# A change to a kernel

A Trainium2 kernel in raw Bass. Each change is traced through the code before it is run; then its result is given, and at the end why.

## The inputs

The reference program's inputs, by name, type and shape:

~~~text
x: float32 [1, 64, 128]
ctx_1024: float32 [1, 6272, 128]
L0_xattn_in_proj_weight: float32 [384, 128]
L0_xattn_in_proj_bias: float32 [384]
L0_xattn_out_proj_weight: float32 [128, 128]
L0_xattn_out_proj_bias: float32 [128]
L0_xattn_lambda_q1: float32 [4]
L0_xattn_lambda_k1: float32 [4]
L0_xattn_lambda_q2: float32 [4]
L0_xattn_lambda_k2: float32 [4]
L0_attn_w_q: float32 [128, 128]
L0_attn_w_k: float32 [128, 128]
L0_attn_w_v: float32 [128, 128]
L0_attn_w_o: float32 [128, 128]
L0_attn_rel_bias_table: float32 [32, 16]
L0_ffn_rw1: float32 [128, 512]
L0_ffn_rb1: float32 [512]
L0_ffn_rw2: float32 [512, 8]
L0_ffn_rb2: float32 [8]
L0_ffn_ew1: float32 [8, 128, 512]
L0_ffn_eb1: float32 [8, 512]
L0_ffn_ew2: float32 [8, 512, 128]
L0_ffn_eb2: float32 [8, 128]
~~~

## The kernel

This version passes the check below. Parts that the changes do not touch are left out, as marked.

~~~python
from contextlib import ExitStack
import numpy as np
import concourse.bass as bass
from concourse import mybir
F32 = mybir.dt.float32
F16 = mybir.dt.float16
U32 = mybir.dt.uint32
ALU = mybir.AluOpType
ACT = mybir.ActivationFunctionType
AX = mybir.AxisListType
P = 128
T = 64
S = 6272
D = 128
H = 16
HD = D // H
SUB = HD // 2
GROUPS = H // 2
GD = 2 * HD
BLK = 32
STK = 4 * GD
VW = HD + 1
KT = S // P
CHUNKS = 7
CK = S // CHUNKS
U = 2 * CHUNKS
UK = S // U
SCALE_IN = 16.0
MSCALE = SCALE_IN * SCALE_IN
MPAIR = float(np.array([MSCALE, MSCALE], np.float16).view(np.float32)[0])
EPS = 1e-5
LAMBDA_INIT = 0.8 - 0.6
E = 8
FH = 512
FC = FH // P
WSCALE = 16.0
N1 = FH + E * FH
N2 = E * FC * D
STAGE = 1024
N_BIAS = 6 * P
HALFROWS = 64
KROWS = 4 * HD
ROW0 = 32
MAX_ROW = (0, 96)
PAIRS = 13
NT = 4
COLS = 2 * T
RING = 3
PROBS = 8
KBUF = 3
CAUGHT_UP = 2
BIAS_AT = 4
SUMS_AT_ROW = (1, 2, 3, 4, 5, 6)
SUMS_AT = (11,)
UNITS_AT = ((1, 1, 1, 1, 1, 1, 2, 1, 1, 2, 1, 1), (1,) * 12, (0,) * 12)
VALUES_AT = ((0, 0, 0, 0, 2, 2, 1, 1, 1, 1, 1, 0), (2, 0, 1, 1, 1, 1, 1, 1, 1, 1, 1, 0), (2, 0, 1, 1, 1, 1, 1, 1, 1, 1, 1, 0))
SPLIT1 = 4 * CK
PER_SLOT = 2 * PAIRS + 1
LAST_E = PER_SLOT * GROUPS - 1
RING_BANK = []
# ... lines 61 to 63 left out
ORDER = [(x.rstrip("0123456789"), int(x.lstrip("kvmqx") or 0)) for x in (
    "k0 k1 x k2 q0 k3 q1 k4 k5 k6 m0 k7 m1 k8 v0 m2 k9 m3 k10 v1 m4 k11 m5 k12 v2 m6 k13 m7 v3 "
    "m8 v4 m9 v5 m10 v6 m11 v7 m12 v8 m13 v9 m14 m15").split()]
UNITS = [x for x in ORDER if x[0] in "kv"]
FIRST_PASS1 = sum(1 for x in ORDER[:ORDER.index(("m", 1))] if x[0] in "kv")
UNIT_BANK = []
# ... lines 70 to 72 left out
WARM = 8
V_BLOCKS = 10
LATE_V = [(40, 4), (44, 4), (48, 1)]
IDLE = (7, 4, 6, 4, 7, 18, 2, 3)
A_COLS = dict(x=D, ident=P, bk=1, bq=GROUPS, maskq=4, wk=D, wv=D, wq=GROUPS * STK)
A_FIRST = A_COLS["x"] + A_COLS["ident"] + 1 + GROUPS + 4
B_COLS = dict(sel=2 * VW, vb=1, bo=D, lamq=2 * SUB, lamk=2 * SUB, wo=D, awq=D, awk=D, awv=D, awo=2 * D,
              maskk=H // 2, maskh=2, tri=E * E, flip=P, rw2=FC * E, ident2=T)
D_COLS = dict(table=H, onehot=2 * T - 1, spread=E * T, biases=N_BIAS, ones=P, rb2=E)
def offsets(cols):
    out, at = {}, 0
    for k, n in cols.items():
        out[k] = (at, at + n)
        at += n
    return out, at
A_AT, A_N = offsets(A_COLS)
B_AT, B_N = offsets(B_COLS)
D_AT, D_N = offsets(D_COLS)
def perceiver_layer(nc, a_in, ctx_in, b_in, w1_in, w2_in, d_in, bias_scratch, kparts_dram, out):
    with ExitStack() as ctx:
        def sb(name, shape, dt=F32):
            return ctx.enter_context(nc.sbuf_tensor(name, shape, dt))
        def sem(name):
            return ctx.enter_context(nc.semaphore(name))
# ... lines 97 to 100 left out
        bparts = sb("bparts", [P, N_BIAS], F16)
        spread16 = sb("spread16", [P, E * T], F16)
# ... lines 103 to 120 left out
        w2p = ctxT[:, 0:N2].bitcast(F16).rearrange("p (a n) -> p a n", a=2)
# ... lines 122 to 151 left out
        kbd = sb("kbd", [P, H // 2, T])
# ... lines 153 to 156 left out
        ssub = sb("ssub", [P, H // 2, T])
# ... lines 158 to 166 left out
        lg = sb("lg", [T, E])
        gt = sb("gt", [T, E, E])
        eq = sb("eq", [T, E, E])
        eqt = sb("eqt", [T, E, E])
        ahead = sb("ahead", [T, E, E])
        rank = sb("rank", [T, E])
        lmx = sb("lmx", [T, 1])
        lsub = sb("lsub", [T, E])
        lexp = sb("lexp", [T, E])
        sel2 = sb("sel2", [T, E])
        den = sb("den", [T, 1])
        rden = sb("rden", [T, 1])
        gdiag = sb("gdiag", [T, E, T])
        gall = ssub
        unscale = sb("unscale", [T, P])
        hs = kst[:, 0, 0:4 * 2 * 8 * T].rearrange("p (b m n) -> p b m n", b=4, m=2)
        gated = kbd
        ysum = sb("ysum", [P, 2, T])
        y = sb("y", [T, D])
        def a_(k):
            return wa[:, A_AT[k][0]:A_AT[k][1]]
        def b_(k, n=P):
            return wb[0:n, B_AT[k][0]:B_AT[k][1]]
        def d_(k, n):
            return wd[0:n, D_AT[k][0]:D_AT[k][1]]
        ident = a_("ident")
        p1 = ctx.enter_context(nc.psum_tensor("p1", [P, 2, 2, 512], F32))
        ring = ctx.enter_context(nc.psum_tensor("ring", [P, RING, 512], F32))
        acc = ctx.enter_context(nc.psum_tensor("acc", [P, 512], F32))
        sums_ps = acc[:, 0:2 * COLS].rearrange("p (s n) -> p s n", s=2)
        a_in_s = sem("a_loaded")
        b_in_s = sem("b_loaded")
        d_in_s = sem("d_loaded")
        w_in = [sem(f"weights_staged{n}") for n in range(2)]
        w_scaled = sem("weights_scaled")
        w_high = sem("weights_high_part")
        w_split = sem("weights_split")
        unscale_set = sem("unscale_set")
        table_in = sem("spare_set")
        warm_set = sem("warm_set")
        kst_set = [sem(f"keys_constant_rows{n}") for n in range(KBUF)]
        ctx_in_s = [sem(f"ctx_loaded{c}") for c in range(CHUNKS)]
        kst0_in = [sem(f"keys0_stacked{c}") for c in range(CHUNKS)]
        kst1_in = [sem(f"keys1_stacked{n}") for n in range(2)]
        kst_in = [sem(f"keys_stacked{n}") for n in range(KBUF)]
        k_out = [sem(f"keys_spread{n}") for n in range(2)]
        wv_in = sem("wv_loaded")
        wq_in = sem("wq_loaded")
        pick_done = sem("permutation_done")
        wqp_done = sem("wq_permuted")
# ... lines 217 to 281 left out
        attn2_done = sem("self_attn_done")
        proj2_ps = sem("self_attention_in_psum")
        x2_done = sem("x2_done")
        hr_ps = sem("router_hidden_in_psum")
        hr_done = sem("router_hidden_done")
        lg_ps = sem("router_logits_in_psum")
        gate_s = sem("gate_steps")
        lexp_done = sem("router_exp_done")
        he_ps = sem("expert_hidden_in_psum")
        hs_done = sem("expert_hidden_done")
        eo_ps = sem("expert_out_in_psum")
        hl_done = sem("expert_hidden_low_done")
        gdiag_done = sem("gates_spread")
        gall_ps = sem("gates_in_psum")
        gall_done = sem("gates_on_all_partitions")
        gated_done = sem("gated_done")
        ysum_done = sem("mixture_summed")
        y_ps = sem("mixture_in_psum")
        y_done = sem("y_done")
        out_done = sem("out_written")
        rel_ps = sem("rel_in_psum")
        rel_sb = sem("rel_in_sbuf")
        rel_out = sem("rel_in_dram")
        rel_in = sem("rel_spread")
        block = ctx.enter_context(nc.Block())
        def entry(g, p, s):
            return PER_SLOT * g + 1 + 2 * p + s + (p == PAIRS - 1 and g < GROUPS - 1)
        def row_entry(g):
            return PER_SLOT * g - 2 if g else 0
        def stacked(g):
            return 32 * (g // KBUF + (g % KBUF == 2))
        def tiles_of(p):
            return range(NT * p, min(NT * p + NT, KT))
        def bank(i):
            return p1[:, i // 2, i % 2, :] if i < 4 else ring[:, i - 4, :] if i < 7 else acc[:, :]
        def rows(s):
            return slice(ROW0 + KROWS * s, ROW0 + KROWS * s + KROWS)
        def tile(s):
            return slice(HALFROWS * s, HALFROWS * s + HALFROWS)
        def by_rows(ap):
            return ap.rearrange("p (c s d a) -> p s d c a", c=2, s=2, a=2)
        po = bank(7)[:, 2 * COLS:2 * COLS + H * VW].rearrange("p (h v) -> p h v", h=H)
        x1_ps = bank(0)[0:T, 0:D]
        x2_ps = bank(4)[0:T, 2 * D:3 * D]
        y_bank = bank(5)[0:T, D:2 * D]
        sc = bank(6).rearrange("p (h k) -> p h k", h=H // 2)
        def q_psum(g0, g1):
            return bank(7 if g0 else 0)[:, T * g0:T * g1].rearrange("p (g t) -> p g t", g=g1 - g0)
        SPLITS = [(p, n, min(n + STAGE, total)) for p, total in enumerate((N1, N2)) for n in range(0, total, STAGE)]
        ALL_READ = LAST_E + 1
        def unit_read(engine, i):
            kind, u = UNITS[i]
            if kind == "v":
                engine.wait_ge(v_read, u + 1)
            elif u % 2 == 0:
                engine.wait_ge(klo_even, u // 2 + 1)
            else:
                engine.wait_ge(k_read, u + 1)
        def bank_read(engine, b, n=len(UNITS)):
            used = [i for i in range(n) if UNIT_BANK[i] == b]
            if used:
                unit_read(engine, used[-1])
        def sums(pe, g):
            pe.wait_ge(acc_saved, g + 1)
            for h in range(2):
                i = 2 * g + h
                last = pe.matmul(po[:, i, :], accs[:, g, COLS * h:COLS * h + COLS],
                                 b_("sel")[:, VW * h:VW * h + VW], start=False, stop=True, skip_group_check=True)
            return last
        def mixture_bias(pe, out, k, n0, n, start=True):
            pe.matmul(out[:, n0:n0 + n], bparts[:, P * k:P * k + P], spread16[:, n0:n0 + n], start=start, stop=False,
                      skip_group_check=True)
        def keep_clock(pe, n):
            for _ in range(n):
                pe.matmul(bank(3)[:, 0:P], warm[:, 0:P], warm[:, 0:P], start=True, stop=True)
        def add_to_bank(pe, out, x):
            pe.matmul(out, ident[0:T, 0:T], x, start=True, stop=False, skip_group_check=True)
        def split_products(pe, out, w, x):
            for wn in range(2):
                for xn_ in range(2):
                    last = pe.matmul(out, w(wn), x(xn_), start=False, stop=True, skip_group_check=True)
            return last
        def tail_pe(pe):
            sums(pe, GROUPS - 1).then_inc(po_ps, 1)
            pe.wait_ge(xbo_done, 1)
# ... lines 367 to 372 left out
            pe.wait_ge(attnT_done, 1)
            pe.matmul(x1_ps, attnT[:, :], b_("wo"), start=False, stop=True, skip_group_check=True).then_inc(proj1_ps, 1)
            pe.wait_ge(ring_read, ALL_READ)
            pe.wait_ge(rel_in, 32)
# ... lines 377 to 379 left out
            pe.wait_ge(xn_done, 2)
            pe.transpose(bank(5)[:, 0:T], xn[:, :], ident[0:T, 0:T]).then_inc(xnT_ps, 1)
            keep_clock(pe, IDLE[3])
            pe.wait_ge(xnT_done, 2)
            pe.matmul(bank(4)[:, 0:T], b_("awq"), x1T[:, 0, :], start=True, stop=True)
            pe.matmul(bank(2)[:, 0:T], b_("awk"), x1T[:, 0, :], start=True, stop=True).then_inc(qk_ps, 1)
            pe.wait_ge(x1_done, 1)
            pe.matmul(bank(7)[:, 0:D], x1T[:, :, :].rearrange("p a t -> p (a t)"), b_("awv"),
# ... lines 388 to 391 left out
            pe.matmul(bank(6), qTs[:, :, :].rearrange("p a t -> p (a t)"), kbd[:, :, :].rearrange("p h k -> p (h k)"),
                      start=False, stop=True, skip_group_check=True).then_inc(sc_ps, 1)
            add_to_bank(pe, x2_ps, x1[:, :])
            keep_clock(pe, IDLE[5])
# ... lines 396 to 414 left out
            pe.transpose(bank(2)[:, 0:2 * T], rspread[:, :, :, :].rearrange("p m h v -> p (m h v)"),
                         ident).then_inc(recT_ps, 1)
            keep_clock(pe, IDLE[7])
            pe.wait_ge(attn2_done, 1)
            for half in range(2):
                last = pe.matmul(x2_ps, attn2[:, half, :], b_("awo")[:, D * half:D * half + D], start=False,
                                 stop=(half == 1), skip_group_check=True)
            last.then_inc(proj2_ps, 1)
            pe.wait_ge(biases_split, 1)
            mixture_bias(pe, bank(6), 4, 0, FC * T)
            for b in range(4):
                mixture_bias(pe, bank(b), b, 0, 8 * T)
            mixture_bias(pe, bank(7), 5, 0, E // 2 * T)
            mixture_bias(pe, bank(6), 5, E // 2 * T, E // 2 * T, start=False)
            pe.wait_ge(xn_done, 3)
            pe.transpose(bank(4)[:, 0:T], xn[:, :], ident[0:T, 0:T]).then_inc(xnT_ps, 1)
            pe.wait_ge(x2_done, 1)
            add_to_bank(pe, y_bank, x2[:, :])
            pe.wait_ge(w_split, len(SPLITS))
            pe.wait_ge(xnT_done, 4)
            for f in range(FC):
                last = split_products(pe, bank(6)[:, T * f:T * f + T],
                                      lambda n: w1p[:, n, P * f:P * f + P], lambda n: x2T[:, n, :])
            last.then_inc(hr_ps, 1)
            def expert_hidden(b):
                for n in range(8):
                    k = FH + (8 * b + n) * P
                    last = split_products(pe, bank(b)[:, T * n:T * n + T],
                                          lambda m: w1p[:, m, k:k + P], lambda m: x2T[:, m, :])
                last.then_inc(he_ps, 1)
            def expert_out(b):
                pe.wait_ge(hl_done, b + 1)
                for n in range(8):
                    e, f = 2 * b + n // FC, n % FC
                    k = (e * FC + f) * D
                    last = split_products(pe, bank(7 if e < E // 2 else 6)[:, T * e:T * e + T],
                                          lambda m: w2p[:, m, k:k + D], lambda m: hs[:, b, m, T * n:T * n + T])
                return last
            expert_hidden(0)
            pe.wait_ge(hr_done, 1)
            pe.matmul(bank(5)[0:T, 0:E], d_("ones", 1)[:, 0:T], d_("rb2", 1), start=False, stop=False,
                      skip_group_check=True)
            for f in range(FC):
                last = pe.matmul(bank(5)[0:T, 0:E], hr[:, f, :], b_("rw2")[:, E * f:E * f + E],
                                 start=False, stop=(f == FC - 1), skip_group_check=True)
            last.then_inc(lg_ps, 1)
            for b in range(1, 4):
                expert_hidden(b)
            expert_out(0)
            expert_out(1).then_inc(eo_ps, 1)
            pe.wait_ge(gdiag_done, 1)
            pe.wait_ge(unscale_set, 1)
            pe.matmul(bank(4), unscale[:, :], gdiag[:, :, :].rearrange("p e t -> p (e t)"), start=True,
                      stop=True).then_inc(gall_ps, 1)
            expert_out(2)
            expert_out(3).then_inc(eo_ps, 1)
            for half in range(2):
                pe.wait_ge(ysum_done, half + 1)
                last = pe.matmul(y_bank, ysum[:, half, :], ident, start=False, stop=(half == 1), skip_group_check=True)
            last.then_inc(y_ps, 1)
        def tail_act(act):
            act.wait_ge(ln_s, 4 + 1)
            nc.scalar.copy(x1[:, :], x1_ps).then_inc(x1_done, 1)
            act.wait_ge(qk_ps, 1)
            for half in range(2):
                nc.scalar.activation(qTs[:, half, :], bank(4)[:, 0:T], ACT.Copy,
                                     scale=b_("maskh")[:, half:half + 1]).then_inc(qT_done, 1)
            act.wait_ge(vbd_zero, 1)
            act.wait_ge(v_ps, 1)
            for h2 in range(2):
                r = T * h2
                nc.scalar.copy(vbd[r:r + T, :, HD * h2:HD * h2 + HD],
                               bank(7)[r:r + T, 0:D].rearrange("p (n h v) -> p n h v", h=2, v=HD)[:, :, h2, :]
                               ).then_inc(vbd_done, 1)
            for n in range(2):
                act.wait_ge(ssub_done, n + 1)
                nc.scalar.activation(sexp[:, 4 * n:4 * n + 4, :], ssub[:, 4 * n:4 * n + 4, :],
                                     ACT.Exp).then_inc(sexp_done, 1)
            act.wait_ge(pT_ps, 2)
            nc.scalar.copy(pT[:, 2:4, :, :].rearrange("p a b t -> p (a b t)"),
                           bank(7)[:, 0:2 * P]).then_inc(pT1_done, 1)
            act.wait_ge(recT_ps, 1)
            nc.scalar.copy(recT[:, :, :].rearrange("p a t -> p (a t)"), bank(2)[:, 0:2 * T]).then_inc(recT_done, 1)
            act.wait_ge(ln_s, 8 + 1)
            nc.scalar.copy(x2[:, :], x2_ps).then_inc(x2_done, 1)
            act.wait_ge(hr_ps, 1)
            nc.scalar.activation(hr[:, :, :].rearrange("p f t -> p (f t)"), bank(6)[:, 0:FC * T], ACT.Relu,
                                 scale=1.0 / WSCALE).then_inc(hr_done, 1)
            for b in range(4):
                act.wait_ge(he_ps, b + 1)
                nc.scalar.activation(hs[:, b, 0, :], bank(b), ACT.Relu).then_inc(hs_done, 1)
                if b == 1:
                    act.wait_ge(gate_s, 3)
                    nc.scalar.activation(lexp[:, :], lsub[:, :], ACT.Exp).then_inc(lexp_done, 1)
            act.wait_ge(gall_ps, 1)
            nc.scalar.copy(gall[:, :, :].rearrange("p e t -> p (e t)"), bank(4)).then_inc(gall_done, 1)
        def deviation(pool, n):
            pool.wait_ge(ln_s, 4 * n + 3)
            nc.gpsimd.tensor_tensor(rstd[:, :], veps[:, :], power[:, :], ALU.pow).then_inc(ln_s, 1)
        def layer_norm(dve, x_ps, x, x_done, n):
            nc.vector.bn_stats(stats[:, :], x_ps).then_inc(ln_s, 1)
            dve.wait_ge(ln_s, 4 * n + 1)
            nc.vector.bn_aggr(mv[:, :], stats[:, :]).then_inc(ln_s, 1)
            dve.wait_ge(ln_s, 4 * n + 2)
            nc.vector.tensor_scalar(veps[:, :], mv[:, 1:2], EPS, None, ALU.add).then_inc(ln_s, 1)
            dve.wait_ge(x_done, 1)
            dve.wait_ge(ln_s, 4 * n + 4)
            nc.vector.tensor_scalar(xn[:, :], x, mv[:, 0:1], rstd[:, 0:1],
                                    ALU.subtract, ALU.mult).then_inc(xn_done, 1)
        def tail_dve(dve):
            dve.wait_ge(po_ps, 1)
# ... lines 526 to 528 left out
            nc.vector.scalar_tensor_tensor(out=o2[:, :, :], in0=po[:, :, 0:HD], scalar=coef[:, 0:1],
                                           in1=rec[:, :].unsqueeze(2).to_broadcast([P, H, HD]),
                                           op0=ALU.mult, op1=ALU.mult).then_inc(attn_done, 1)
            dve.wait_ge(attnT_ps, 1)
            nc.vector.tensor_scalar(attnT[:, :], bank(5)[:, 0:T], vbt[:, 0:1], None, ALU.add).then_inc(attnT_done, 1)
            dve.wait_ge(proj1_ps, 1)
            layer_norm(dve, x1_ps, x1[:, :], x1_done, 1)
            dve.wait_ge(xnT_ps, 2)
            nc.vector.tensor_copy(x1T[:, :, :],
                                  bank(5)[:, 0:T].unsqueeze(1).to_broadcast([P, 2, T])).then_inc(xnT_done, 1)
            dve.wait_ge(qk_ps, 1)
            nc.vector.tensor_tensor(kbd[:, :, :], bank(2)[:, 0:T].unsqueeze(1).to_broadcast([P, H // 2, T]),
                                    b_("maskk").unsqueeze(2).to_broadcast([P, H // 2, T]), ALU.mult).then_inc(qk_done, 1)
            dve.wait_ge(sc_ps, 1)
            nc.vector.tensor_reduce(smx[:, :], sc, AX.X, ALU.max).then_inc(smx_done, 1)
            dve.wait_ge(smx_done, 1)
            for n in range(2):
# ... lines 546 to 549 left out
            for n in range(2):
                dve.wait_ge(sexp_done, n + 1)
                nc.vector.tensor_reduce(ssum[:, 4 * n:4 * n + 4], sexp[:, 4 * n:4 * n + 4, :], AX.X,
                                        ALU.add).then_inc(ssum_done, 1)
                if n == 0:
                    dve.wait_ge(pT_ps, 1)
# ... lines 556 to 561 left out
            nc.vector.tensor_copy(rspread[:, :, 0:2, :], rec2[:, :].rearrange("p (m h) -> p m h", h=2)
                                  .unsqueeze(3).to_broadcast([P, 4, 2, HD])).then_inc(rspread_done, 1)
            dve.wait_ge(pv_ps, 1)
            dve.wait_ge(recT_done, 1)
            nc.vector.tensor_tensor(attn2[:, :, :].rearrange("p a t -> p (a t)"), bank(4)[:, 0:2 * T],
                                    recT[:, :, :].rearrange("p a t -> p (a t)"), ALU.mult).then_inc(attn2_done, 1)
            dve.wait_ge(proj2_ps, 1)
            layer_norm(dve, x2_ps, x2[:, :], x2_done, 2)
# ... lines 570 to 573 left out
            def low_hidden(b):
                dve.wait_ge(hs_done, b + 1)
                nc.vector.scalar_tensor_tensor(out=hs[:, b, 1, :], in0=bank(b), scalar=0.0, in1=hs[:, b, 0, :],
                                               op0=ALU.max, op1=ALU.subtract).then_inc(hl_done, 1)
            dve.wait_ge(lg_ps, 1)
            nc.vector.tensor_copy(lg[:, :], bank(5)[0:T, 0:E]).then_inc(gate_s, 1)
            dve.wait_ge(gate_s, 1)
            nc.vector.tensor_reduce(lmx[:, :], lg[:, :], AX.X, ALU.max).then_inc(gate_s, 1)
            dve.wait_ge(gate_s, 2)
            nc.vector.tensor_scalar(lsub[:, :], lg[:, :], lmx[:, 0:1], None, ALU.subtract).then_inc(gate_s, 1)
            other = lg[:, :].unsqueeze(1).to_broadcast([T, E, E])
            own = lg[:, :].unsqueeze(2).to_broadcast([T, E, E])
# ... lines 586 to 588 left out
            nc.vector.tensor_tensor(eqt[:, :, :].rearrange("p a b -> p (a b)"), eq[:, :, :].rearrange("p a b -> p (a b)"),
                                    b_("tri", T), ALU.mult).then_inc(gate_s, 1)
            dve.wait_ge(gate_s, 6)
            nc.vector.tensor_tensor(ahead[:, :, :], gt[:, :, :], eqt[:, :, :], ALU.add).then_inc(gate_s, 1)
            dve.wait_ge(gate_s, 7)
            nc.vector.tensor_reduce(rank[:, :], ahead[:, :, :], AX.X, ALU.add).then_inc(gate_s, 1)
            low_hidden(0)
            dve.wait_ge(gate_s, 8)
            dve.wait_ge(lexp_done, 1)
            nc.vector.scalar_tensor_tensor(out=sel2[:, :], in0=rank[:, :], scalar=2.0, in1=lexp[:, :],
                                           op0=ALU.is_lt, op1=ALU.mult).then_inc(gate_s, 1)
            dve.wait_ge(gate_s, 9)
            nc.vector.tensor_reduce(den[:, :], sel2[:, :], AX.X, ALU.add).then_inc(gate_s, 1)
            dve.wait_ge(gate_s, 10)
            nc.vector.reciprocal(rden[:, :], den[:, :]).then_inc(gate_s, 1)
            low_hidden(1)
            dve.wait_ge(gate_s, 11)
            nc.vector.scalar_tensor_tensor(
                out=gdiag[:, :, :], in0=sel2[:, :].unsqueeze(2).to_broadcast([T, E, T]), scalar=rden[:, 0:1],
                in1=ident[0:T, 0:T].unsqueeze(1).to_broadcast([T, E, T]), op0=ALU.mult, op1=ALU.mult
            ).then_inc(gdiag_done, 1)
            for b in range(2, 4):
                low_hidden(b)
            dve.wait_ge(gall_done, 1)
            for n in range(2):
                half = slice(E // 2 * n, E // 2 * n + E // 2)
                dve.wait_ge(eo_ps, n + 1)
                nc.vector.tensor_tensor(gated[:, half, :].rearrange("p e t -> p (e t)"),
                                        bank(7 - n)[:, E // 2 * T * n:E // 2 * T * (n + 1)],
                                        gall[:, half, :].rearrange("p e t -> p (e t)"), ALU.mult).then_inc(gated_done, 1)
                dve.wait_ge(gated_done, n + 1)
                nc.vector.tensor_reduce(ysum[:, n, :], gated[:, half, :].rearrange("p e t -> p t e"), AX.X,
                                        ALU.add).then_inc(ysum_done, 1)
            dve.wait_ge(y_ps, 1)
            nc.vector.tensor_copy(y[:, :], y_bank).then_inc(y_done, 1)
        def load_context(engine, c):
            engine.dma_start(ctxT[:, CK * c:CK * c + CK], ctx_in[:, CK * c:CK * c + CK]).then_inc(ctx_in_s[c], 16)
        @block.sync
        def _(sp):
            def stack_part(g, a, k0, k1, keys, done):
                dst = kst[ROW0 + a:ROW0 + 2 * KROWS:2, g % KBUF, k0:k1]
                src = keys[GD * g:GD * g + GD, a, k0:k1].unsqueeze(1).to_broadcast([GD, 2, k1 - k0])
                sp.dma_start(dst, src).then_inc(done, 16)
            def spread_keys(n):
                k0, k1 = SPLIT1 * n, (SPLIT1, S)[n]
                sp.dma_start(kparts_dram[:, :, k0:k1], kparts[:, :, k0:k1]).then_inc(k_out[n], 16)
            A_WV, A_WQ = A_AT["wv"][0], A_AT["wq"][0]
# ... lines 636 to 669 left out
            for half in range(2):
                src = bass.AP(bias_scratch.tensor, bias_scratch.offset + half * (H // 2) * n,
                              [[1, T], [n, H // 2], [1, T]])
                sp.dma_start(relb[T * half:T * half + T, :, :], src).then_inc(rel_in, 16)
            sp.wait_ge(y_done, 1)
            sp.dma_start(out, y[:, :]).then_inc(out_done, 16)
            sp.wait_ge(out_done, 16)
        @block.gpsimd
        def _(pool):
            nc.gpsimd.memset(power[:, :], -0.5).then_inc(power_set, 1)
            nc.gpsimd.memset(negmax[:, :, :].rearrange("p a n -> p (a n)"), 0.0).then_inc(nm_zero, 1)
            nc.gpsimd.memset(kst[:, 1, :].bitcast(F32), MPAIR).then_inc(kst_set[1], 1)
            pool.wait_ge(power_set, 1)
            deviation(pool, 0)
            pool.wait_ge(wq_in, 16)
            for g in range(1, GROUPS):
                nc.gpsimd.tensor_copy(wqp[:, STK * g:STK * g + STK].rearrange("p (s d c a) -> p s d c a", s=2, c=2, a=2),
                                      by_rows(a_("wq")[:, STK * g:STK * g + STK])).then_inc(wqp_done, 1)
            for u in range(1, U, 2):
                n = u // 2
                k = slice(UK * u, UK * u + UK)
                pool.wait_ge(k_read, u + 1)
                nc.gpsimd.tensor_copy(kparts[:, 0, k], kf[:, n % 2, :]).then_inc(khi_odd, 1)
                pool.wait_ge(khi_odd, n + 1)
                nc.gpsimd.tensor_tensor(kparts[:, 1, k], kf[:, n % 2, :], kparts[:, 0, k],
                                        ALU.subtract).then_inc(klo_odd, 1)
            pool.wait_ge(q_part, 1)
            nc.gpsimd.tensor_tensor(
                qraw[:, 1:GROUPS, :].rearrange("p g (a t) -> p g a t", a=2),
                qpart[:, 1:GROUPS, :].unsqueeze(2).to_broadcast([P, GROUPS - 1, 2, T]),
                msub[:, :].unsqueeze(1).unsqueeze(3).to_broadcast([P, GROUPS - 1, 2, T]),
                ALU.mult).then_inc(q_done, 1)
            nc.gpsimd.memset(kst[:, 2, :].bitcast(F32), MPAIR).then_inc(kst_set[2], 1)
            nc.gpsimd.memset(vall[:, :, :, :].rearrange("p t g (h v) -> p (t g h) v", v=VW)[:, :, HD:VW],
                             1.0).then_inc(ones_set, 1)
            nc.gpsimd.memset(vbd[:, :, :].rearrange("p a v -> p (a v)"), 0.0).then_inc(vbd_zero, 1)
            nc.gpsimd.memset(rspread[:, :, :, :].rearrange("p m h v -> p (m h v)"), 0.0).then_inc(rspread_zero, 1)
            nc.gpsimd.memset(unscale[:, :], 1.0 / WSCALE ** 2).then_inc(unscale_set, 1)
            for c in range(CHUNKS):
                pool.wait_ge(kst0_in[c], 32)
            for n in range(2):
                pool.wait_ge(k_out[n], 16)
                pool.wait_ge(kst1_in[n], 32)
            pool.wait_ge(unscale_set, 1)
            pool.wait_ge(v_read, V_BLOCKS + len(LATE_V))
            def load(n):
                p, k0, k1 = SPLITS[n]
                pool.dma_start(stage[:, n % 2, 0:k1 - k0], (w1_in, w2_in)[p][:, k0:k1]).then_inc(w_in[n % 2], 16)
            load(0)
            load(1)
            for n, (p, k0, k1) in enumerate(SPLITS):
                part = (w1p, w2p)[p]
                w = stage[:, n % 2, 0:k1 - k0]
                pool.wait_ge(w_in[n % 2], 16 * (n // 2 + 1))
                nc.gpsimd.tensor_scalar(w, w, WSCALE, None, ALU.mult).then_inc(w_scaled, 1)
                pool.wait_ge(w_scaled, n + 1)
                nc.gpsimd.tensor_copy(part[:, 0, k0:k1], w).then_inc(w_high, 1)
                pool.wait_ge(w_high, n + 1)
                nc.gpsimd.tensor_tensor(part[:, 1, k0:k1], w, part[:, 0, k0:k1], ALU.subtract).then_inc(w_split, 1)
                if n + 2 < len(SPLITS):
                    pool.wait_ge(w_split, n + 1)
                    load(n + 2)
            nb = N_BIAS - D
            both, low = slice(0, 2 * BLK), slice(BLK, 2 * BLK)
            pool.wait_ge(d_in_s, 16)
            pool.wait_ge(w_split, len(SPLITS))
            nc.gpsimd.memset(bparts[:, :].bitcast(U32), 0).then_inc(bias_s, 1)
            nc.gpsimd.memset(spread16[:, :].bitcast(U32), 0).then_inc(bias_s, 1)
            nc.gpsimd.tensor_scalar(bscaled[:, 0:nb], d_("biases", 2 * BLK)[:, 0:nb], WSCALE, None,
                                    ALU.mult).then_inc(bias_s, 1)
            nc.gpsimd.tensor_scalar(bscaled[:, nb:N_BIAS], d_("biases", 2 * BLK)[:, nb:N_BIAS], WSCALE ** 2, None,
                                    ALU.mult).then_inc(bias_s, 1)
            pool.wait_ge(bias_s, 4)
            nc.gpsimd.tensor_copy(spread16[both, :], d_("spread", 2 * BLK)).then_inc(bias_s, 1)
            nc.gpsimd.tensor_copy(bparts[both, :], bscaled[:, :]).then_inc(bias_s, 1)
            pool.wait_ge(bias_s, 6)
            nc.gpsimd.tensor_tensor(bparts[low, :], bscaled[low, :], bparts[low, :],
                                    ALU.subtract).then_inc(biases_split, 1)
            pool.wait_ge(biases_split, 1)
            for n in (1, 2):
                deviation(pool, n)
        @block.scalar
        def _(act):
            for c in range(2):
                load_context(act, c)
            act.wait_ge(table_in, 1)
            nc.scalar.activation(spare[:, :], spare[:, :], ACT.Exp)
            def save_values(t0, nt, src):
                dst = vall[:, t0:t0 + nt, :, :].rearrange("p t g (h v) -> p t (g h) v", v=VW)[:, :, :, 0:HD]
                nc.scalar.copy(dst, src.rearrange("p (t h v) -> p t h v", t=nt, v=HD)).then_inc(v_read, 1)
            act.wait_ge(wk_done, 2)
            for kind, u in ORDER:
                if kind in "kv":
                    i = UNITS.index((kind, u))
                    act.wait_ge(unit_full, i + 1)
                if kind == "k" and u % 2 == 0:
                    nc.scalar.activation(kparts[:, 0, UK * u:UK * u + UK], bank(UNIT_BANK[i])[:, 0:UK],
                                         ACT.Identity, bias=bk16[:, :]).then_inc(k_read, 1)
                elif kind == "k":
                    if u >= 4:
                        act.wait_ge(klo_odd, u // 2 - 1)
                    nc.scalar.activation(kf[:, u // 2 % 2, :], bank(UNIT_BANK[i])[:, 0:UK],
                                         ACT.Identity, bias=bk16[:, :]).then_inc(k_read, 1)
                elif kind == "v":
                    save_values(NT * u, NT, bank(UNIT_BANK[i]))
                elif (kind, u) == ("q", 1):
                    act.wait_ge(q_ps, 2)
                    act.wait_ge(qmask, 3)
                    nc.scalar.activation(qlow[:, 1:GROUPS, :], q_psum(1, GROUPS), ACT.Copy,
                                         scale=mlow16[:, 0:1]).then_inc(q_low, 1)
            def max_row(g):
                act.wait_ge(ring_full, row_entry(g) + 1)
                nc.scalar.copy(qmax[:, g % 2, :], bank(RING_BANK[row_entry(g)])[:, 0:COLS]).then_inc(ring_read, 1)
            def exponents(g, p):
                q = PAIRS * g + p
                n = len(tiles_of(p))
                for s in range(2):
                    e = entry(g, p, s)
                    act.wait_ge(ring_full, e + 1)
                    nc.scalar.activation(probs[:, q % PROBS, s, 0:n, :],
                                         bank(RING_BANK[e])[:, 0:n * COLS].rearrange("p (i n) -> p i n", n=COLS),
                                         ACT.Exp, scale=SUB ** -0.5 / MSCALE).then_inc(ring_read, 1)
            def save_sums(g):
                act.wait_ge(probs_free, PAIRS * (g + 1))
                nc.scalar.copy(accs[:, g, :], acc[:, 0:2 * COLS]
                               ).then_inc(acc_saved, 1)
            max_row(0)
            for g in range(GROUPS):
                for p in range(PAIRS):
# ... lines 799 to 801 left out
                    if g == 0 and p < len(LATE_V):
                        t0, nt = LATE_V[p]
                        act.wait_ge(unit_full, len(UNITS) + p + 1)
                        save_values(t0, nt, bank(7)[:, 0:nt * D])
                    if g > 0 and p == 0:
                        save_sums(g - 1)
                    if g == GROUPS - 1 and p == 5:
                        act.wait_ge(lam_s, 2)
                        nc.scalar.activation(lame[:, :], lamd[:, :], ACT.Exp).then_inc(lam_e, 1)
            save_sums(GROUPS - 1)
            tail_act(act)
        @block.vector
        def _(dve):
# ... lines 815 to 818 left out
            nc.vector.bn_stats(stats[:, :], a_("x")[0:T, :]).then_inc(ln_s, 1)
            nc.vector.tensor_scalar(bk16[:, :], a_("bk"), SCALE_IN, None, ALU.mult).then_inc(wk_done, 1)
            dve.wait_ge(ln_s, 1)
            nc.vector.bn_aggr(mv[:, :], stats[:, :]).then_inc(ln_s, 1)
            dve.wait_ge(ln_s, 2)
            nc.vector.tensor_scalar(veps[:, :], mv[:, 1:2], EPS, None, ALU.add).then_inc(ln_s, 1)
            nc.vector.tensor_copy(pick[:, :].rearrange("p (s d c a) -> p s d c a", s=2, c=2, a=2),
                                  by_rows(ident[:, 0:STK])).then_inc(pick_done, 1)
            nc.vector.tensor_scalar(wk16[:, :], a_("wk"), SCALE_IN, None, ALU.mult).then_inc(wk_done, 1)
            by_sub = ident[:, ROW0:ROW0 + 2 * KROWS].rearrange("p (s a r) -> p a s r", s=2, a=2)
            nc.vector.tensor_reduce(msub[:, :], by_sub, AX.XY, ALU.add).then_inc(qmask, 1)
            nc.vector.tensor_reduce(mlow[:, :], ident.rearrange("p (n c) -> p n c", c=4)[:, :, 2:4], AX.XY,
                                    ALU.add).then_inc(qmask, 1)
            dve.wait_ge(qmask, 2)
            nc.vector.tensor_scalar(mlow16[:, :], mlow[:, :], SCALE_IN, None, ALU.mult).then_inc(qmask, 1)
            dve.wait_ge(ln_s, 4)
            nc.vector.tensor_scalar(xn[:, :], a_("x")[0:T, :], mv[:, 0:1], rstd[:, 0:1],
                                    ALU.subtract, ALU.mult).then_inc(xn_done, 1)
            def split_queries(g0, g1, done):
                nc.vector.scalar_tensor_tensor(out=qpart[:, g0:g1, :], in0=q_psum(g0, g1), scalar=SCALE_IN,
                                               in1=qlow[:, g0:g1, :], op0=ALU.mult, op1=ALU.subtract).then_inc(done, 1)
            def chunk_max(n):
                g, u = n // U, n % U
                dve.wait_ge(p1_full, n + 1)
                nc.vector.tensor_reduce(mx[:, g % 2, :, u], p1[:, n % 2, :, 0:UK], AX.X, ALU.max).then_inc(p1_empty, 1)
                if u == U - 1:
                    dve.wait_ge(p1_empty, n + 1)
                    if g > 1:
                        dve.wait_ge(ring_read, row_entry(g - 2) + 1)
                    nc.vector.tensor_reduce(negmax[:, g % 2, MAX_ROW[0]:MAX_ROW[1] + 1:MAX_ROW[1] - MAX_ROW[0]],
                                            mx[:, g % 2, :, :], AX.X, ALU.max, negate=True).then_inc(m_ready, 1)
            dve.wait_ge(nm_zero, 1)
            for kind, u in ORDER:
# ... lines 852 to 905 left out
            def project_keys(u):
                i = UNITS.index(("k", u))
                bank_read(pe, UNIT_BANK[i], i)
                pe.wait_ge(ctx_in_s[u // 2], 16)
                pe.matmul(bank(UNIT_BANK[i])[:, 0:UK], wk16[:, :], ctxT[:, UK * u:UK * u + UK],
                          start=True, stop=True).then_inc(unit_full, 1)
            def project_values(t0, nt, dst):
                if t0 == 0:
                    pe.wait_ge(wv_in, 16)
                for t in range(nt):
                    k = P * (t0 + t)
                    last = pe.matmul(dst[:, P * t:P * t + P], ctxT[:, k:k + P], a_("wv"), start=True, stop=True)
                last.then_inc(unit_full, 1)
            def project_queries(g0, g1):
                for g in range(g0, g1):
                    for s in range(2):
                        c = STK * g + KROWS * s
                        last = pe.matmul(q_psum(g0, g1)[rows(s), g - g0, :], wqp[:, c:c + KROWS], xnT[:, :], start=False, stop=True,
                                         skip_group_check=True)
                last.then_inc(q_ps, 1)
# ... lines 926 to 959 left out
            def entry_free(e):
                used = [n for n in range(e) if RING_BANK[n] == RING_BANK[e]]
                if used:
                    pe.wait_ge(ring_read, used[-1] + 1)
                elif RING_BANK[e] < 4:
                    pe.wait_ge(p1_empty, U * GROUPS)
                else:
                    bank_read(pe, RING_BANK[e])
            def logits(g, p, s, i):
                t = NT * p + i
                return pe.matmul(bank(RING_BANK[entry(g, p, s)])[:, COLS * i:COLS * i + COLS],
                                 kst[tile(s), g % KBUF, P * t:P * t + P], qmax[tile(s), g % 2, :],
                                 start=True, stop=True)
# ... lines 973 to 1030 left out
            def units(n):
                nonlocal issued
                for _ in range(min(n, U * GROUPS - issued)):
                    pass1(issued)
                    issued += 1
            def next_values(n):
                for _ in range(n):
                    values(*waiting.pop(0))
# ... lines 1039 to 1090 left out
def _buckets():
    half, exact, far = 16, 8, 128
    out = []
    for d in range(1 - T, T):
        n = abs(d)
        large = exact + int(np.float32(np.log(np.float32(max(n, 1)) / np.float32(exact)))
                            / np.float32(np.log(far / exact)) * np.float32(half - exact))
        out.append((half if d > 0 else 0) + (n if n < exact else min(large, half - 1)))
    return out
def _pack(cols, total, rows, parts):
    a = np.zeros((rows, total), np.float32)
    for k, v in parts.items():
        a[0:v.shape[0], cols[k][0]:cols[k][1]] = v
    return a
def kernel(**inputs):
# ... lines 1106 to 1108 left out
    L = "L0_"
# ... lines 1110 to 1131 left out
    b = _pack(B_AT, B_N, P, dict(
        sel=sel, vb=inb[2 * D:, None], ident2=np.tile(np.eye(T), (2, 1)),
# ... lines 1134 to 1155 left out
    args = [nc.dram_tensor(k, v.shape, F32, kind="ExternalInput").ap() for k, v in arrays.items()]
    scratch = nc.dram_tensor("relative_bias", (H, 2 * T - 1), F32, kind="Internal").ap()
    kparts = nc.dram_tensor("key_parts", (D, 2, S), F16, kind="Internal").ap()
    out = nc.dram_tensor("out_dram", (T, D), F32, kind="ExternalOutput").ap()
# ... lines 1160 to 1163 left out
~~~

## The check

Each version is built for the chip and then run in the instruction-level simulator with its race detector on. The run must end, and the outputs must be finite and agree with the reference within bounds. A version can fail by a data race, a semaphore race, a deadlock, NaN or inf, wrong values, a read of memory that it has not written, or a refusal by the build. The simulator fills memory that was never written with NaN and refuses most reads of bytes that still belong to an earlier tile.

## Change 1, to the kernel above

~~~diff
--- before.py
+++ after.py
@@ -176,12 +176,10 @@
         sel2 = sb("sel2", [T, E])
         den = sb("den", [T, 1])
         rden = sb("rden", [T, 1])
-        gdiag = sb("gdiag", [T, E, T])
-        gall = ssub
-        unscale = sb("unscale", [T, P])
+        gates = sb("gates", [T, E])
+        gate2 = sb("gate2", [P, E // 2])
         hs = kst[:, 0, 0:4 * 2 * 8 * T].rearrange("p (b m n) -> p b m n", b=4, m=2)
-        gated = kbd
-        ysum = sb("ysum", [P, 2, T])
+        ymix = sb("ymix", [P, D])
         y = sb("y", [T, D])
         def a_(k):
             return wa[:, A_AT[k][0]:A_AT[k][1]]
@@ -201,7 +199,6 @@
         w_scaled = sem("weights_scaled")
         w_high = sem("weights_high_part")
         w_split = sem("weights_split")
-        unscale_set = sem("unscale_set")
         table_in = sem("spare_set")
         warm_set = sem("warm_set")
         kst_set = [sem(f"keys_constant_rows{n}") for n in range(KBUF)]
@@ -291,11 +288,10 @@
         hs_done = sem("expert_hidden_done")
         eo_ps = sem("expert_out_in_psum")
         hl_done = sem("expert_hidden_low_done")
-        gdiag_done = sem("gates_spread")
-        gall_ps = sem("gates_in_psum")
-        gall_done = sem("gates_on_all_partitions")
-        gated_done = sem("gated_done")
-        ysum_done = sem("mixture_summed")
+        gates_done = sem("gates_done")
+        gate2_ps = sem("gates_by_expert_in_psum")
+        gate2_done = sem("gates_by_expert_done")
+        ymix_done = sem("mixture_summed")
         y_ps = sem("mixture_in_psum")
         y_done = sem("y_done")
         out_done = sem("out_written")
@@ -324,6 +320,9 @@
         x1_ps = bank(0)[0:T, 0:D]
         x2_ps = bank(4)[0:T, 2 * D:3 * D]
         y_bank = bank(5)[0:T, D:2 * D]
+        gate2_bank = bank(4)[:, 0:E // 2]
+        def two_experts(n):
+            return bank((7, 6, 0, 1)[n])[:, (0, 2, 0, 0)[n] * D:(1, 3, 1, 1)[n] * D]
         sc = bank(6).rearrange("p (h k) -> p h k", h=H // 2)
         def q_psum(g0, g1):
             return bank(7 if g0 else 0)[:, T * g0:T * g1].rearrange("p (g t) -> p g t", g=g1 - g0)
@@ -351,6 +350,9 @@
         def mixture_bias(pe, out, k, n0, n, start=True):
             pe.matmul(out[:, n0:n0 + n], bparts[:, P * k:P * k + P], spread16[:, n0:n0 + n], start=start, stop=False,
                       skip_group_check=True)
+        def experts_bias(pe, n):
+            pe.matmul(two_experts(n), spread16[:, 2 * T * n:2 * T * n + 2 * T], bparts[:, P * 5:P * 5 + P],
+                      start=(n != 1), stop=False, skip_group_check=True)
         def keep_clock(pe, n):
             for _ in range(n):
                 pe.matmul(bank(3)[:, 0:P], warm[:, 0:P], warm[:, 0:P], start=True, stop=True)
@@ -424,8 +426,8 @@
             mixture_bias(pe, bank(6), 4, 0, FC * T)
             for b in range(4):
                 mixture_bias(pe, bank(b), b, 0, 8 * T)
-            mixture_bias(pe, bank(7), 5, 0, E // 2 * T)
-            mixture_bias(pe, bank(6), 5, E // 2 * T, E // 2 * T, start=False)
+            for n in range(2):
+                experts_bias(pe, n)
             pe.wait_ge(xn_done, 3)
             pe.transpose(bank(4)[:, 0:T], xn[:, :], ident[0:T, 0:T]).then_inc(xnT_ps, 1)
             pe.wait_ge(x2_done, 1)
@@ -444,12 +446,17 @@
                 last.then_inc(he_ps, 1)
             def expert_out(b):
                 pe.wait_ge(hl_done, b + 1)
-                for n in range(8):
-                    e, f = 2 * b + n // FC, n % FC
-                    k = (e * FC + f) * D
-                    last = split_products(pe, bank(7 if e < E // 2 else 6)[:, T * e:T * e + T],
-                                          lambda m: w2p[:, m, k:k + D], lambda m: hs[:, b, m, T * n:T * n + T])
-                return last
+                if b >= 2:
+                    experts_bias(pe, b)
+                for f in range(FC):
+                    for hn in range(2):
+                        for wn in range(2):
+                            for e in range(2):
+                                n = FC * e + f
+                                k = (FC * 2 * b + n) * D
+                                last = pe.matmul(two_experts(b)[T * e:T * e + T, :], hs[:, b, hn, T * n:T * n + T],
+                                                 w2p[:, wn, k:k + D], start=False, stop=True, skip_group_check=True)
+                last.then_inc(eo_ps, 1)
             expert_hidden(0)
             pe.wait_ge(hr_done, 1)
             pe.matmul(bank(5)[0:T, 0:E], d_("ones", 1)[:, 0:T], d_("rb2", 1), start=False, stop=False,
@@ -461,17 +468,16 @@
             for b in range(1, 4):
                 expert_hidden(b)
             expert_out(0)
-            expert_out(1).then_inc(eo_ps, 1)
-            pe.wait_ge(gdiag_done, 1)
-            pe.wait_ge(unscale_set, 1)
-            pe.matmul(bank(4), unscale[:, :], gdiag[:, :, :].rearrange("p e t -> p (e t)"), start=True,
-                      stop=True).then_inc(gall_ps, 1)
+            expert_out(1)
+            pe.wait_ge(gates_done, 1)
+            for e in range(2):
+                last = pe.matmul(gate2_bank[T * e:T * e + T, :], ident[0:T, 0:T],
+                                 gates[:, :].rearrange("p (n e) -> p e n", e=2)[:, e, :], start=True, stop=True)
+            last.then_inc(gate2_ps, 1)
             expert_out(2)
-            expert_out(3).then_inc(eo_ps, 1)
-            for half in range(2):
-                pe.wait_ge(ysum_done, half + 1)
-                last = pe.matmul(y_bank, ysum[:, half, :], ident, start=False, stop=(half == 1), skip_group_check=True)
-            last.then_inc(y_ps, 1)
+            expert_out(3)
+            pe.wait_ge(ymix_done, 4)
+            pe.matmul(y_bank, b_("ident2"), ymix[:, :], start=False, stop=True, skip_group_check=True).then_inc(y_ps, 1)
         def tail_act(act):
             act.wait_ge(ln_s, 4 + 1)
             nc.scalar.copy(x1[:, :], x1_ps).then_inc(x1_done, 1)
@@ -506,8 +512,6 @@
                 if b == 1:
                     act.wait_ge(gate_s, 3)
                     nc.scalar.activation(lexp[:, :], lsub[:, :], ACT.Exp).then_inc(lexp_done, 1)
-            act.wait_ge(gall_ps, 1)
-            nc.scalar.copy(gall[:, :, :].rearrange("p e t -> p (e t)"), bank(4)).then_inc(gall_done, 1)
         def deviation(pool, n):
             pool.wait_ge(ln_s, 4 * n + 3)
             nc.gpsimd.tensor_tensor(rstd[:, :], veps[:, :], power[:, :], ALU.pow).then_inc(ln_s, 1)
@@ -603,22 +607,20 @@
             nc.vector.reciprocal(rden[:, :], den[:, :]).then_inc(gate_s, 1)
             low_hidden(1)
             dve.wait_ge(gate_s, 11)
-            nc.vector.scalar_tensor_tensor(
-                out=gdiag[:, :, :], in0=sel2[:, :].unsqueeze(2).to_broadcast([T, E, T]), scalar=rden[:, 0:1],
-                in1=ident[0:T, 0:T].unsqueeze(1).to_broadcast([T, E, T]), op0=ALU.mult, op1=ALU.mult
-            ).then_inc(gdiag_done, 1)
+            nc.vector.tensor_scalar(gates[:, :], sel2[:, :], rden[:, 0:1], 1.0 / WSCALE ** 2,
+                                    ALU.mult, ALU.mult).then_inc(gates_done, 1)
             for b in range(2, 4):
                 low_hidden(b)
-            dve.wait_ge(gall_done, 1)
-            for n in range(2):
-                half = slice(E // 2 * n, E // 2 * n + E // 2)
+            dve.wait_ge(gate2_ps, 1)
+            nc.vector.tensor_copy(gate2[:, :], gate2_bank).then_inc(gate2_done, 1)
+            dve.wait_ge(gate2_done, 1)
+            dve.wait_ge(eo_ps, 1)
+            nc.vector.tensor_scalar(ymix[:, :], two_experts(0), gate2[:, 0:1], None, ALU.mult).then_inc(ymix_done, 1)
+            for n in range(1, 4):
                 dve.wait_ge(eo_ps, n + 1)
-                nc.vector.tensor_tensor(gated[:, half, :].rearrange("p e t -> p (e t)"),
-                                        bank(7 - n)[:, E // 2 * T * n:E // 2 * T * (n + 1)],
-                                        gall[:, half, :].rearrange("p e t -> p (e t)"), ALU.mult).then_inc(gated_done, 1)
-                dve.wait_ge(gated_done, n + 1)
-                nc.vector.tensor_reduce(ysum[:, n, :], gated[:, half, :].rearrange("p e t -> p t e"), AX.X,
-                                        ALU.add).then_inc(ysum_done, 1)
+                dve.wait_ge(ymix_done, n)
+                nc.vector.scalar_tensor_tensor(out=ymix[:, :], in0=two_experts(n), scalar=gate2[:, n:n + 1], in1=ymix[:, :],
+                                               op0=ALU.mult, op1=ALU.add).then_inc(ymix_done, 1)
             dve.wait_ge(y_ps, 1)
             nc.vector.tensor_copy(y[:, :], y_bank).then_inc(y_done, 1)
         def load_context(engine, c):
@@ -704,13 +706,11 @@
                              1.0).then_inc(ones_set, 1)
             nc.gpsimd.memset(vbd[:, :, :].rearrange("p a v -> p (a v)"), 0.0).then_inc(vbd_zero, 1)
             nc.gpsimd.memset(rspread[:, :, :, :].rearrange("p m h v -> p (m h v)"), 0.0).then_inc(rspread_zero, 1)
-            nc.gpsimd.memset(unscale[:, :], 1.0 / WSCALE ** 2).then_inc(unscale_set, 1)
             for c in range(CHUNKS):
                 pool.wait_ge(kst0_in[c], 32)
             for n in range(2):
                 pool.wait_ge(k_out[n], 16)
                 pool.wait_ge(kst1_in[n], 32)
-            pool.wait_ge(unscale_set, 1)
             pool.wait_ge(v_read, V_BLOCKS + len(LATE_V))
             def load(n):
                 p, k0, k1 = SPLITS[n]
~~~

### Trace

1. The diff, hunk by hunk:
 - Tensors: `gdiag`, `gall`, `unscale`, `gated`, `ysum` go. `gates` [64,8], `gate2` [128,4] and `ymix` [128,128] arrive.
 - Semaphores: six go (`unscale_set`, `gdiag_done`, `gall_ps`, `gall_done`, `gated_done`, `ysum_done`). Four arrive (`gates_done`, `gate2_ps`, `gate2_done`, `ymix_done`).
 - Views: `gate2_bank` is bank 4, columns 0:4. `two_experts(n)` is bank 7 0:128, bank 6 256:384, bank 0 0:128, bank 1 0:128.
 - `experts_bias` is new and replaces two `mixture_bias` calls.
 - `expert_out` swaps its operands, places two experts on partition halves and increments `eo_ps` itself.
 - PE: two gate matmuls into bank 4, then one final matmul with `ident2`.
 - ACT: the `gall` copy goes.
 - DVE: `gates`, the `gate2` copy, and four multiply(-add)s into `ymix`.
 - Pool: the `unscale` memset and its wait go.

2. Space. Removed per partition: 8·64·4 = 2048, plus 512 and 512 bytes. Added: 32 + 16 + 512. The footprint shrinks, and so does the semaphore count.

3. Bias shapes. `experts_bias(0)` uses stationary `spread16[:, 0:128]` and moving `bparts[:, 640:768]`, both F16 with K=128, giving out [128,128]. Columns 0:64 of `spread16` are expert 0's tokens and 64:128 expert 1's, so row 64e+t gets the bias of expert 2n+e. For n=3 the slice is 384:512, and E*T = 512. `pe.wait_ge(biases_split, 1)` precedes it; the pool raises that only after `bias_s` reaches 6, so both tensors are complete.

4. Do the written bits suit n=1, which has start=False? `mixture_bias(pe, bank(6), 4, 0, FC * T)` comes first with start=True, M=128. The Trainium skill's PSUM page says such a matmul clears the bits of the whole bank over the quadrants written, here all four. It then sets columns 0:256 only. Columns 256:384 have clear bits, so the n=1 bias overwrites. Router columns 0:256 stay disjoint.

5. Expert products, first trip (b=0, f=0, hn=0, wn=0): e=0 gives n=0, k=0, out bank 7 partitions 0:64; e=1 gives n=4, k=4·128=512, partitions 64:128. Stationary `hs[:, 0, 0, 256:320]` is [128,64], moving `w2p[:, 0, 512:640]` is [128,128]. Middle trip (b=2, f=1, e=1): n=5, k=(16+5)·128 = 2688, which is expert 5, chunk 1; `expert_hidden(2)` with n=5 used k=FH+21·128, the same expert and chunk. Last trip (b=3, f=3, e=1): n=7, k=31·128=3968, ending at 4096 = N2. The result is hs.T @ w2 in [t,d] orientation, with all four high/low products. Output starts at 0 and 64 are legal column tiles, both with row tile 0. All are start=False onto bits that the bias set in every quadrant.

6. Do banks 0 and 1 still have readers when `experts_bias(pe, 2)` restarts bank 0? It follows `pe.wait_ge(hl_done, 3)`. `low_hidden(0..2)` have then finished on the DVE, and the last waited `hs_done` ≥ 3, so ACT's reads of banks 0 to 2 are done too. For b=3, `hl_done` ≥ 4 covers bank 1. During `expert_out(2)` the DVE may still read bank 3, a different bank. PE writes of hidden products to bank 0 precede on the same queue, and matmuls complete in order. This reuse is guarded.

7. Bank 6 during `expert_out(1)`: ACT's read for `hr` ended before `pe.wait_ge(hr_done, 1)`. Bank 7's earlier readers were upstream of the bias matmul at the same place in the old code; the new bias stands there too and covers a similar area. Some of those attention lines are left out (tail_pe), and the diff does not touch them.

8. Gate transport. `gates` = sel2·rden/256: one tensor input, one [T,1] pointer, one immediate. `gate_s` ≥ 11 orders sel2 and rden. The view "p (n e) -> p e n" at e takes columns e, e+2, e+4, e+6, so gate2[64e+t, n] = gates[t, 2n+e], matching step 5. Two start=True matmuls write partitions 0:64 and 64:128, separate quadrants, so neither clears the other's bits. All 128 rows of the four columns are written before the DVE copy behind `gate2_ps`.

9. Is bank 4 free at that point? It held `x2_ps` and the transposed xn. PE has passed `x2_done` ≥ 1 (ACT's copy) and `xnT_done` ≥ 4; the statistics read of x2 precedes xn on the DVE chain, so it is finished as well. Nobody else reads bank 4 afterwards, because ACT's `gall` copy is gone.

10. The `ymix` chain: the first multiply waits `gate2_done` 1 and `eo_ps` 1, reading bank 7. Then n=1 waits `eo_ps` 2 and `ymix_done` 1, bank 6; n=2 waits 3 and 2, bank 0; n=3 waits 4 and 3, bank 1. Each instruction has one PSUM tensor input. In-place output equals in1 element for element. When the DVE reads bank 7, PE may be in banks 6, 4, 0 or 1; when it reads bank 6, in 4, 0 or 1; at bank 0, in bank 1. No pair shares a bank. `eo_ps` is raised on the last matmul of each call, whose predecessors complete first. Expected total is 4, and the code yields 4 increments.

11. The final product: `ident2` is eye(64) tiled twice, [128,64], so out[t,d] = ymix[t,d] + ymix[64+t,d], shape [64,128], matching `y_bank`. PE waits `ymix_done` ≥ 4. The x2 seed came with start=True in bank 5; the router's start=False writes to columns 0:8 leave its bits set, so this accumulates. The DVE's `lg` read of bank 5 precedes the gates that PE has waited for.

12. Can the engines wait in a circle? DVE order: low_hidden(0), low_hidden(1), gates, low_hidden(2), low_hidden(3), wait gate2_ps. PE order: expert_out(0) needs hl 1, expert_out(1) needs hl 2, then gates, then gate2_ps, then hl 3 and 4. Each item needed comes earlier on the other queue. ACT's `lexp` after b=1 needs only gate_s 3, raised before low_hidden(0).

13. Removed waits. PE's `unscale_set` wait protected only `unscale`. The pool's wait also proved that its earlier memsets of kst 2, the vall ones, vbd and rspread had completed before the `stage` loads. Does a later write rely on that? Those four hold constants consumed by attention or by the tail, after the loads may start, so stage, w1p and w2p could not overlay them even in the passing kernel. Older pool work on `kparts` and `kf` is covered through `k_out` and `kst1_in`, whose DMAs move the finished key parts; `ctxT` is covered by `v_read`. Pool reads for `q_done` lie upstream of the exponents that precede the late `v_read` values. The declaration of `stage` is left out, so this stays the least visible spot, though no printed conflict remains. Losing the `gall` and `gated` aliases only frees ssub and kbd.

14. Weighing: scaling (256 on bias and products, 1/256 in gates), orientation and expert numbering agree, and no wait is unmet. The riskiest new access is the restart of banks 0 and 1 by `experts_bias`, closed by `pe.wait_ge(hl_done, b + 1)`. The remaining doubt lies in the dropped pool wait and unseen aliases. The forecast is that it passes.

Verdict before the run: it passes the check (chance of passing: 90 in 100).

### Result

The version passed the check. It also gave the right result on a Trainium2 chip.

## Why change 1 passed

A near version failed with a data race:

~~~text
PsumBankConflict: PSUM bank conflict (core 0): DVE READ(ring) and the earlier PE WRITE(ring) both use PSUM bank 6, partitions 0-31, and nothing orders them: the earlier instruction is PE instruction #1912 and engine DVE is only synchronized with PE instructions through #1885.
Prior Instruction I-3723 :  PE Matmult out=[dt.float32@ring_set+1408:[[1536, 64], [1, 128]]] in=[dt.float16@ctxT_set+7552:[[12544, 128], [1, 128]], dt.float16@kst_set+3264:[[18816, 128], [1, 64]]] start_tensor_calc=False stop_tensor_calc=True tile_size=(128, 64) tile_position=(0, 0) 
[cut]
~~~

From that version to this one:

~~~diff
--- before.py
+++ after.py
@@ -323,5 +323,5 @@
         gate2_bank = bank(4)[:, 0:E // 2]
         def two_experts(n):
-            return bank(7 if n < 2 else 6)[:, D * n:D * n + D]
+            return bank((7, 6, 0, 1)[n])[:, (0, 2, 0, 0)[n] * D:(1, 3, 1, 1)[n] * D]
         sc = bank(6).rearrange("p (h k) -> p h k", h=H // 2)
         def q_psum(g0, g1):
@@ -351,4 +351,7 @@
             pe.matmul(out[:, n0:n0 + n], bparts[:, P * k:P * k + P], spread16[:, n0:n0 + n], start=start, stop=False,
                       skip_group_check=True)
+        def experts_bias(pe, n):
+            pe.matmul(two_experts(n), spread16[:, 2 * T * n:2 * T * n + 2 * T], bparts[:, P * 5:P * 5 + P],
+                      start=(n != 1), stop=False, skip_group_check=True)
         def keep_clock(pe, n):
             for _ in range(n):
@@ -424,7 +427,6 @@
             for b in range(4):
                 mixture_bias(pe, bank(b), b, 0, 8 * T)
-            for n in range(4):
-                pe.matmul(two_experts(n), spread16[:, 2 * T * n:2 * T * n + 2 * T], bparts[:, P * 5:P * 5 + P],
-                          start=(n == 0), stop=False, skip_group_check=True)
+            for n in range(2):
+                experts_bias(pe, n)
             pe.wait_ge(xn_done, 3)
             pe.transpose(bank(4)[:, 0:T], xn[:, :], ident[0:T, 0:T]).then_inc(xnT_ps, 1)
@@ -445,4 +447,6 @@
             def expert_out(b):
                 pe.wait_ge(hl_done, b + 1)
+                if b >= 2:
+                    experts_bias(pe, b)
                 for f in range(FC):
                     for hn in range(2):
~~~

The easiest place to break is the overlap of mixing and expert products. After `dve.wait_ge(eo_ps, n + 1)` the DVE reads `two_experts(n)` while PE can already be issuing the products of a later pair; for pairs 1 and 2 that includes `expert_out(n + 1)`. The new `two_experts`, with `bank((7, 6, 0, 1)[n])`, puts each pair in its own bank.

The near version used `bank(7 if n < 2 else 6)`, so pairs 2 and 3 shared bank 6. Its message gives the PE write as `ring_set+1408`: 1408 = 2·512 + 384, pair 3's columns. Operand offsets 3264 and 7552 decode to b=3, f=3, hn=0, wn=1, e=0, the 27th product of `expert_out(3)`. 1912 − 27 = 1885, the last product of `expert_out(2)`, which is where `eo_ps` reaches 3. The DVE read is therefore likely the mix of pair 2. Disjoint columns do not help: the Trainium skill's PSUM page, like the message, goes by bank and quadrant.

Bank 7 was shared too, but `dve.wait_ge(gate2_ps, 1)` puts its reads after `expert_out(1)`.

Banks 0 and 1 held hidden activations, so their bias had to move behind `pe.wait_ge(hl_done, b + 1)`, by which point ACT and DVE have read them. `start=(n != 1)` clears stale bits there and keeps the router's bits in bank 6.

The trace in hindsight. The forecast was right. Steps 6 and 10 decided it: the restart of banks 0 and 1 is guarded, and the mixing reads never share a bank with products in flight.

Step 10 is false in "PE may be in banks 6, 4, 0 or 1" and, for the bank 6 read, "in 4, 0 or 1". Both reads follow `dve.wait_ge(gate2_ps, 1)`, so products can be in flight only in banks 0 and 1. Its conclusion stands.

Step 13 rested partly on left-out lines: the declaration of `stage` and the aliases around it. The pass settles in the simulator that the dropped `unscale_set` wait leaves no race, and the chip run gave the right result. Step 7 also leaned on left-out attention lines.

To carry over. When a consumer starts reading one PSUM result while the matmuls for the next are issued, check that the two lie in different banks, not merely different columns. If a bank is taken over from earlier data, check that its first new write waits for the last old reader.
